# A change to a kernel

A Trainium2 kernel in raw Bass. Each change is traced through the code before it is run; then its result is given, and at the end why.

## The inputs

From the reference program:

~~~python
kernel_name = 'mk_pixart_seq_d2_seqx_r8_ae5c6a'
~~~

The reference program's inputs, by name, type and shape:

~~~text
x: float32 [4, 512, 128]
cond_1024: float32 [4, 128]
ctx_1024: float32 [4, 77, 128]
L0_xcond_ln_gamma: float32 [128]
L0_xcond_ln_beta: float32 [128]
L0_xcond_Wq: float32 [128, 128]
L0_xcond_Wk: float32 [128, 128]
L0_xcond_Wv: float32 [128, 128]
L0_xcond_router_W: float32 [384, 3]
L0_xcond_router_b: float32 [3]
L0_xcond_e_w1: float32 [3, 384, 256]
L0_xcond_e_b1: float32 [3, 256]
L0_xcond_e_w2: float32 [3, 256, 128]
L0_xcond_e_b2: float32 [3, 128]
L0_xcond_gate_w1: float32 [384, 128]
L0_xcond_gate_b1: float32 [128]
L0_xcond_gate_w2: float32 [128, 128]
L0_xcond_gate_b2: float32 [128]
L0_xcond_out_w: float32 [128, 128]
L0_xcond_out_b: float32 [128]
L1_xcond_W_mod: float32 [128, 768]
L1_xcond_b_mod: float32 [768]
L1_xcond_W_qkv: float32 [128, 384]
L1_xcond_b_qkv: float32 [384]
L1_xcond_W_proj: float32 [128, 128]
L1_xcond_b_proj: float32 [128]
L1_xcond_W_qc: float32 [128, 128]
L1_xcond_b_qc: float32 [128]
L1_xcond_W_kvc: float32 [128, 256]
L1_xcond_b_kvc: float32 [256]
L1_xcond_W_cproj: float32 [128, 128]
L1_xcond_b_cproj: float32 [128]
L1_xcond_W_mlp1: float32 [128, 512]
L1_xcond_b_mlp1: float32 [512]
L1_xcond_W_mlp2: float32 [512, 128]
L1_xcond_b_mlp2: float32 [128]
~~~

## The kernel

This version passes the check below. Parts that the changes do not touch are left out, as marked.

~~~python
from contextlib import ExitStack
import concourse.bass as bass
from concourse import mybir
ALU = mybir.AluOpType
ACT = mybir.ActivationFunctionType
AX_X = mybir.AxisListType.X
F32 = mybir.dt.float32
BF16 = mybir.dt.bfloat16
P = 128
NB = 4
C = 4
T = C * P
H = 128
S = 77
NH = 16
HD = H // NH
E = 3
G = 4
NG = NH // G
TILE = 32
KP = 96
SP_ = 96
ROW_M = 64
NZ = 7
# ... lines 25 to 27 left out
SELF_SCALE = float(HD) ** -0.5
PROTO_SCALE = float(H) ** -0.5
LAG = 6
RING = 8
F_G, F_WR, F_VP, F_HB, F_SHA, F_SCA, F_RB, F_N = 0, S, S + E, S + E + H, S + E + H + NZ, S + E + H + NZ + 1, \
    S + E + H + NZ + 2, S + E + H + NZ + 2 + E
HIDDEN = [2 * E] + list(range(2 * E))
B_SHM, B_SCM, B_VC, B_N = 0, 1, 2, 2 + NH * TILE
LOADS = {
    "w_first": {"Wq Wk Wv": 3 * H, "router_W": 3 * E, "W_kvc": 2 * H},
    "w_hidden": {"w1": 3 * NZ * H},
# ... lines 39 to 43 left out
    "over_front": {"gate_b2": H, "b_qkv v": H},
    "over_back": {"b_proj": H, "b_cproj": H, "b_mlp2": H},
}
WIDTHS = {load: sum(parts.values()) for load, parts in LOADS.items()}
ROWS = ["b1"] + (NZ - 1) * [""] + ["gamma", "beta", "b_mod"] + 5 * [""] + ["b_q", "b_k", "b_qc", "b_kc", "b_mlp1"] + \
# ... lines 49 to 54 stand in the diff
PLAN = [
    [["f:h0"], ["f:h1"], ["t:av", "f:h2"]],
    [["t:o3", "f:gate"], ["f:h3"], ["t:aT", "f:h4"]],
    [["a:m1/V", "t:proj"], ["f:e0", "a:m1/TASG"], ["f:h5"]],
    [["b:ln1"], ["f:h6"], ["f:h7", "f:e1"]],
    [["b:cT/V"], ["b:cT/TASG"], ["f:e2", "b:qc"]],
    [["a:o0"], ["a:m2/V", "f:ln1"], ["a:m2/TASG"]],
    [["f:xnT/V", "e:load"], ["f:xnT/TASG"], ["b:cn0"]],
    [["f:k"], ["f:q"], ["b:cn1"]],
    [["b:cm/V", "f:v"], ["b:cm/TASG"], ["e:fpar", "e:ln0"]],
    [["a:o1"], ["a:m3/V", "b:cs0"], ["b:cav0", "b:cs1"]],
    [["a:m3/TASG", "b:co0"], ["b:cav1", "b:cs2"], ["b:co1"]],
    [["b:cav2"], ["b:cs3", "e:nxT"], ["b:co2"]],
    [["b:cav3"], ["b:co3"], ["b:caT", "e:scores"]],
    [["a:o2", "b:cproj"], ["b:ln2"], ["e:wT", "n:m0/V"]],
    [["n:m0/TASG", "b:xT"], ["b:m0", "b:m1"], ["b:m2", "e:evT"]],
    [["b:m3"], ["e:router"], ["b:mlp", "e:probs"]],
# ... lines 72 to 79 left out
        step, _, engines = entry.partition("/")
        chain, step = step.split(":")
# ... lines 82 to 94 left out
        run(b, has_attn=0 <= b < NB, has_front=0 <= b + 1 < NB, has_back=0 <= b - 1 < NB)
def build(nc, a, out):
    ctx = ExitStack()
    with ctx:
        def sb(name, shape, dt=F32):
            return ctx.enter_context(nc.sbuf_tensor(name, shape, dt))
# ... lines 101 to 110 left out
        identb = sb("identb", [P, P], BF16)
# ... lines 112 to 115 left out
        fpar = sb("fpar", [P, F_N])
# ... lines 117 to 121 left out
        nxT = sb("nxT", [P, T])
# ... lines 123 to 126 left out
        wT = sb("wT", [P, T])
        evT = sb("evT", [P, T])
# ... lines 129 to 141 left out
        qS = sb("qS", [KP, NH, T], BF16)
        kS = sb("kS", [KP, NH, T], BF16)
        vS = sb("vS", [P, C, NH, TILE])
# ... lines 145 to 148 left out
        pT = sb("pT", [P, RING, T])
# ... lines 150 to 152 left out
        aT = oT
# ... lines 154 to 164 left out
        cT = sb("cT", [P, T])
# ... lines 166 to 168 left out
        qcS = sb("qcS", [KP, NH, T], BF16)
        cmx = sb("cmx", [P, C, NH])
        cmr = sb("cmr", [P, C, NH])
        cmp_ = sb("cmp", [P, C, 3, NH], BF16)
        cmrow = sb("cmrow", [3 * NH, T], BF16)
        cpT = sb("cpT", [SP_, G, T])
        crec = sb("crec", [P, C, G])
        can = sb("can", [P, C, NH, HD])
# ... lines 177 to 205 left out
        w1 = part("w1", 3, NZ, H)
# ... lines 207 to 212 left out
        kcp = within("z", 3 * NB * S // 2).bitcast(BF16).rearrange("p (j n) -> p j n", j=3)
        q_dram = nc.dram_tensor("q_parts", (3, P, T), BF16, kind="Internal").ap()
        k_dram = nc.dram_tensor("k_parts", (3, P, T), BF16, kind="Internal").ap()
        qc_dram = nc.dram_tensor("qc_parts", (3, P, T), BF16, kind="Internal").ap()
        m_dram = nc.dram_tensor("m_parts", (3 * G, T), BF16, kind="Internal").ap()
        cm_dram = nc.dram_tensor("cm_parts", (3 * NH, T), BF16, kind="Internal").ap()
# ... lines 219 to 225 stand in the diff
        FRONT_ACT = ["rexp", "tanh0", "tanh1", "gate"] + [f"tanh{z}" for z in range(2, NZ)]
        BACK_VEC = ["stats1", "aggr1", "xhat1", "n1", "nrest", "n2", "n3", "stats2", "aggr2", "xhat2"]
        BACK_POOL = ["eps1", "rstd1", "qrest", "qpart2", "qc_parts", "x1b", "w2g", "gbm", "eps2", "rstd2", "x2gb"]
        ATTN_POOL = ["wpg", "gbp", "x0gb"]
        HALF = 2 * len(RUNS) + 1
        per = {
            "x_loaded": 16, "fpar_loaded": 16, "q_kept": 16, "k_kept": 16, "half0": 16 * HALF, "half1": 16 * HALF,
            "front_filled": len(FRONT), "front_drained": len(FRONT), "front_vec": len(FRONT_VEC),
            "front_pool": len(FRONT_POOL), "front_act": len(FRONT_ACT),
            "nat_scored": NH * C, "nat_reduced": NH * C, "s_scored": NH * C, "exp_done": NH * C, "av_used": NH * C,
            "av_drained": NG, "m_vec": 4 * NG, "m_filled": NG, "m_drained": NG, "m_kept": 16 * NG,
            "m_placed": 16 * NG, "o_filled": len(OUT), "o_drained": len(OUT), "o_vec": NG, "v_placed": 1,
            "attn_pool": len(ATTN_POOL), "bpar_loaded": 16 * (3 + len(RUNS)), "back_filled": len(BACK),
            "back_drained": len(BACK), "back_vec": len(BACK_VEC), "back_pool": len(BACK_POOL), "qc_kept": 16,
            "qc_placed": 16 * len(RUNS), "cn_scored": NH, "cn_reduced": NH, "cm_kept": 16, "cm_placed": 16,
            "cs_scored": NH, "cexp_done": NH, "gelu_done": 1, "co_vec": NG, "y_stored": 16,
        }
        sem = {name: ctx.enter_context(nc.semaphore(name)) for name in per}
        def upto(name, b, k):
            return (b + 1) * per[name] + k
# ... lines 246 to 248 left out
        def after(engine, name, b, steps, step):
            engine.wait_ge(sem[name], upto(name, b, steps.index(step) + 1))
        FILLS = ["cols", "ctxT", "ctxhT", "wq0T", "kpT", "G", "vp", "kc", "vc", "hb", "rbias", "mod", "gates0",
                 "gates1", "ew2Ta", "ew2Tb", "w2oa", "w2ob", "b2o"]
        SETUP_VEC = ["stats", "aggr", "cols", "ctxT", "ctxhat", "condrep", "b2rep", "ctxhT", "wq0T", "kpT", "G",
                     "wr", "vp", "kcf", "kpart1", "krest", "kpart2", "kc_parts", "vc", "hb", "rbias", "silurep",
                     "mod", "gates0", "gates1", "ew2Ta", "ew2Tb", "w2oa", "w2ob", "b2o"]
        s_filled = ctx.enter_context(nc.semaphore("setup_filled"))
        s_vec = ctx.enter_context(nc.semaphore("setup_vec"))
        s_silu = ctx.enter_context(nc.semaphore("setup_silu"))
        s_rstd = ctx.enter_context(nc.semaphore("setup_rstd"))
        s_consts = ctx.enter_context(nc.semaphore("constants_ready"))
# ... lines 261 to 268 stand in the diff
            engine.wait_ge(s_vec, SETUP_VEC.index(step) + 1)
        def fill_bank(step):
            return ps[:, FILLS.index(step) % 8, :]
        loads = {
# ... lines 273 to 278 left out
            "front": [(over_front[:, :], a["over_front"].partition_broadcast(P)), (w_front[:, :], a["w_front"])],
            "rest": [(over_back[:, :], a["over_back"].partition_broadcast(P)), (w_back[:, :], a["w_back"])],
        }
        loaded = {w: ctx.enter_context(nc.semaphore(f"loaded_{w}")) for w in loads}
        def col(name, j=0, n=1):
            at = ROWS.index(name) + j
            return cols[:, at:at + n]
        def weights(engine, *when):
            for w in when:
                engine.wait_ge(loaded[w], 16 * len(loads[w]))
# ... lines 289 to 291 left out
            return t.unsqueeze(len(t.shape)).to_broadcast([*t.shape, n])
        def chunk(t, c):
            return t[:, c * P:(c + 1) * P]
# ... lines 295 to 301 stand in the diff
            begin(sp, ["x_loaded", "fpar_loaded", "q_kept", "k_kept", "half0", "half1", "m_kept", "m_placed",
                       "bpar_loaded", "qc_kept", "qc_placed", "cm_kept", "cm_placed", "y_stored"])
# ... lines 304 to 319 stand in the diff
                done = sem[f"half{half}"]
                for first, last, qpart, kpart in RUNS:
                    rows_t = slice(HD * first, HD * last)
                    sp.dma_start(qS[rows_t, heads, :], run_of(q_dram, qpart, last - first)[:, heads, :]
                                 ).then_inc(done, 16)
                    sp.dma_start(kS[rows_t, heads, :], run_of(k_dram, kpart, last - first)[:, heads, :]
                                 ).then_inc(done, 16)
                sp.dma_start(qS[ROW_M:ROW_M + 3, heads, :], kS[KP - 3:KP, 0:NH // 2, :]
                             ).then_inc(done, 16)
            def front(step, b):
                if step == "load":
# ... lines 331 to 336 stand in the diff
                                 ).then_inc(sem["fpar_loaded"], 16)
                if step == "k":
# ... lines 339 to 345 left out
            def attn(step, b):
                if step[0] == "m":
# ... lines 348 to 352 left out
                    sp.dma_start(qS[ROW_M:ROW_M + 3, g * G:g * G + G, :], m_dram.rearrange("(s h) n -> s h n", s=3)
                                 ).then_inc(sem["m_placed"], 16)
            def back(step, b, _):
                if step == "ln1":
                    after(sp, "back_drained", b - 1, BACK, "mlp")
                    sp.wait_ge(sem["cs_scored"], upto("cs_scored", b - 1, NH))
# ... lines 359 to 375 left out
                if step == "cm":
                    after(sp, "back_drained", b, BACK, "cm")
                    sp.dma_start(cm_dram, cmrow[:, :]).then_inc(sem["cm_kept"], 16)
# ... lines 379 to 381 left out
                if step == "mlp":
                    after(sp, "back_drained", b, BACK, "mlp")
# ... lines 384 to 394 left out
        def _(pool):
            begin(pool, ["front_pool", "back_pool", "attn_pool"])
            def const(ins, sem_=s_consts):
                ins.then_inc(sem_, 1)
            const(nc.gpsimd.memset(identf[:, :], 0.0))
            const(nc.gpsimd.memset(identb[:, :], 0.0))
            pool.wait_ge(s_consts, 2)
            for m in (identf, identb):
                const(nc.gpsimd.affine_select(out=m[:, :], in_=m[:, :], compare_op=ALU.not_equal, fill=1.0,
                                              base=0, pattern=[[-1, P]], channel_multiplier=1))
            const(nc.gpsimd.memset(minus_half[:, :], -0.5))
            pool.wait_ge(s_consts, CONSTS)
            def inv_sqrt(done, steps, b, var, eps, out_, name_eps, name_rstd):
                nc.gpsimd.tensor_scalar(out_, var, eps, None, ALU.add).then_inc(sem[done], 1)
                after(pool, done, b, steps, name_eps)
                nc.gpsimd.tensor_tensor(out_, out_, minus_half[:, :], ALU.pow).then_inc(sem[done], 1)
            drained(pool, "aggr")
# ... lines 412 to 428 stand in the diff
                    probs = lg[:, 3, :, :]
                    did(nc.gpsimd.tensor_tensor(rb[:, :, :], over(b2oB[:, 0, :], C), along(probs[:, :, 0], H), ALU.mult))
                    for e in (1, 2):
                        if e == 2:
                            after(pool, "front_pool", b, FRONT_POOL, "rb1")
                        did(nc.gpsimd.tensor_tensor(rt[:, :, :], over(b2oB[:, e, :], C), along(probs[:, :, e], H), ALU.mult))
# ... lines 435 to 439 left out
                if step == "k":
                    after(pool, "front_drained", b, FRONT, "k")
# ... lines 442 to 446 left out
            def back(step, b, _):
# ... lines 448 to 452 left out
                if step == "qc":
                    after(pool, "back_drained", b, BACK, "qc")
# ... lines 455 to 473 left out
            def fold(b):
# ... lines 475 to 478 left out
                ga = gates[:, bass.ds(b, 1), 0, :]
                did(nc.gpsimd.tensor_tensor(wpg[:, :].unsqueeze(1), wproj.unsqueeze(1), ga, ALU.mult))
# ... lines 481 to 488 stand in the diff
                        fold(b)
                    for place in places:
                        do_place(place, "G", {"front": front, "attn": lambda step, b: None, "back": back}, b)
            iterations(run)
        @block.scalar
        def _(act):
            begin(act, ["front_drained", "front_act", "exp_done", "av_drained", "m_drained", "o_drained",
# ... lines 496 to 507 stand in the diff
                if step == "nxT":
                    drain(nxT[:, :], fb, done, scale=col("gamma"), bias=col("beta"))
                if step == "scores":
                    after(act, "front_vec", b, FRONT_VEC, "pneg")
                    for c in range(C):
                        ins = nc.scalar.activation(pw[:, c, :], fb[:, c * (S + E):c * (S + E) + S], ACT.Exp,
                                                   bias=pm[:, 1, c:c + 1], scale=PROTO_SCALE,
                                                   accum_out=pm[:, 2, c:c + 1])
                    ins.then_inc(sem[done], 1)
                if step == "wT":
                    drain(wT[0:S, :], fb[0:S, :], done)
                if step == "evT":
                    drain(evT[:, :], fb, done)
                if step == "router":
                    after(act, "front_vec", b, FRONT_VEC, "lsub")
                    nc.scalar.activation(lg[:, 2, :, :], lg[:, 1, :, :], ACT.Exp).then_inc(sem["front_act"], 1)
# ... lines 524 to 529 stand in the diff
                    if n < NZ:
                        zi = HIDDEN[n]
                        drain(z[:, zi, :], fb, done, bias=fpar[:, F_HB + zi:F_HB + zi + 1])
                    if n:
                        after(act, done, b, FRONT, f"h{n - 1}")
                        if n > 2:
                            after(act, "front_vec", b, FRONT_VEC, f"silu{n - 3}")
                        else:
                            after(act, "front_vec", b - 1, FRONT_VEC, f"silu{NZ - 1}")
                        nc.scalar.activation(th[:, n % 2, :], z[:, HIDDEN[n - 1], :], ACT.Tanh, scale=0.5
                                             ).then_inc(sem["front_act"], 1)
                if step == "gate":
                    after(act, done, b, FRONT, "gate")
                    nc.scalar.activation(gz[:, :, :], gz[:, :, :], ACT.Tanh, scale=0.5).then_inc(sem["front_act"], 1)
                if step == "xnT":
                    drain(xnT[:, :], fb, done, scale=fpar[:, F_SCA:F_SCA + 1], bias=fpar[:, F_SHA:F_SHA + 1])
                if step in ("q", "k"):
# ... lines 547 to 550 left out
                    drain(whole[:, :], fb, done, bias=bias)
            def attn(step, b):
                if step == "av":
                    take(b, NG - 1)
                if step[0] == "m":
# ... lines 556 to 558 left out
                    drain(mrow[:, :], m_bank[0:3 * G, 0:T], "m_drained")
                if step == "aT":
                    after(act, "o_filled", b, OUT, "aT")
                    drain(aT[:, :], xb, "o_drained")
            def take(b, g):
                act.wait_ge(sem["av_used"], upto("av_used", b, G * C * (g + 1)))
                if g == 0:
                    after(act, "o_filled", b - 1, OUT, "proj")
                else:
# ... lines 568 to 573 stand in the diff
                if step == "cT":
                    drain(cT[:, :], bb, done)
                if step == "qc":
                    after(act, "qc_kept", b - 1, range(16), 15)
                    nc.scalar.activation(qcp[:, 0, :], bb, ACT.Identity, bias=col("b_qc"))
# ... lines 579 to 593 stand in the diff
                if step == "caT":
                    drain(caT[:, :], bb, done)
                if step == "xT":
                    drain(mT[:, :], bb, done, scale=bpar[:, B_SCM:B_SCM + 1], bias=bpar[:, B_SHM:B_SHM + 1])
                if step in ("m0", "m1", "m2", "m3"):
                    j = int(step[1])
                    if j == 0 and has_attn:
                        after(act, "front_filled", min(b + 2, NB - 1), FRONT, "e2")
                    drain(hm[:, j, :], bb, done, bias=col("b_mlp1", j))
                    if j == 3:
                        after(act, done, b, BACK, "m3")
                        flat = hm[:, :, :].rearrange("p j t -> p (j t)")
                        nc.scalar.activation(flat, flat, ACT.Gelu_apprx_tanh).then_inc(sem["gelu_done"], 1)
            def exps(b, s, pair):
                for hh in (2 * pair, 2 * pair + 1):
                    j = s * G + hh
                    act.wait_ge(sem["s_scored"], upto("s_scored", b, j + 1))
                    act.wait_ge(sem["av_used"], upto("av_used", b, j + 1 - RING))
                    nc.scalar.activation(pT[:, j % RING, :], sco[:, j % 2, :], ACT.Exp, scale=SELF_SCALE
                                         ).then_inc(sem["exp_done"], 1)
            def run(b, has_attn, has_front, has_back):
                engine = {"front": front, "attn": attn, "back": back}
                for s, places in enumerate(PLAN):
                    for n, place in enumerate(places):
                        if has_attn and n < 2:
                            exps(b, s, n)
                        if has_attn and n == 2 and s % C == 0 and s:
# ... lines 621 to 624 left out
        def _(dve):
            begin(dve, ["front_vec", "nat_reduced", "m_vec", "o_vec", "v_placed", "back_vec", "cn_reduced", "co_vec"])
            def zero(ins):
                ins.then_inc(s_vzeros, 1)
            def setup(ins):
# ... lines 630 to 636 stand in the diff
                ins = nc.vector.bn_stats(st[0:S, b, :], ctxn[0:S, b, :])
            setup(ins)
            drained(dve, "stats")
# ... lines 640 to 646 left out
            dve.wait_ge(s_rstd, 2)
            drained(dve, "aggr")
# ... lines 649 to 652 left out
            drained(dve, "cols")
# ... lines 654 to 672 left out
            drained(dve, "kcf")
            setup(nc.vector.tensor_copy(kcp[:, HI, :], kcf[:, :]))
            drained(dve, "kpart1")
            setup(nc.vector.tensor_tensor(kcf[:, :], kcf[:, :], kcp[:, HI, :], ALU.subtract))
            drained(dve, "krest")
            setup(nc.vector.tensor_copy(kcp[:, MID, :], kcf[:, :]))
            drained(dve, "kpart2")
# ... lines 680 to 714 left out
                                              fill_bank(step)[:, 0:n * H], half, None, ALU.mult))
            filled(dve, "b2o")
            weights(dve, "experts", "front", "rest")
# ... lines 718 to 729 stand in the diff
            drained(dve, "b2o")
            def stats(src, st_, mv_, done, steps, b, name):
                for c in range(C):
                    ins = nc.vector.bn_stats(st_[:, c, :], src[:, c, :])
                ins.then_inc(sem[done], 1)
                after(dve, done, b, steps, name)
                for c in range(C):
                    ins = nc.vector.bn_aggr(mv_[:, c, :], st_[:, c, :])
                ins.then_inc(sem[done], 1)
            def normalize(out_, src, mv_, rstd_, done):
                for c in range(C):
                    ins = nc.vector.tensor_scalar(out_[:, c, :], src[:, c, :], mv_[:, c, 0:1], rstd_[:, c:c + 1],
# ... lines 742 to 747 stand in the diff
                    after(dve, "front_vec", b, FRONT_VEC, name)
                if step in ("router", "gate", "e0", "e1", "e2", "v", "scores"):
                    after(dve, "front_filled", b, FRONT, step)
# ... lines 751 to 753 left out
                if step == "nxT":
                    after(dve, "front_pool", b, FRONT_POOL, "rstd")
                    normalize(xh, x, mv, rstd, "front_vec")
                if step == "scores":
                    dve.wait_ge(sem["fpar_loaded"], upto("fpar_loaded", b, 16))
                    sc = fb[:, 0:C * (S + E)].rearrange("p (c n) -> p c n", c=C)
                    did(nc.vector.reduce_max(pm[:, 0, :], sc[:, :, 0:S], AX_X))
                    did(nc.vector.tensor_tensor(lg[:, 0, :, :], sc[:, :, S:S + E], over(fpar[:, F_RB:F_RB + E], C), ALU.add))
                    wait("pmax")
                    did(nc.vector.tensor_scalar(pm[:, 1, :], pm[:, 0, :], -PROTO_SCALE, None, ALU.mult))
                if step == "wT":
                    after(dve, "front_drained", b, FRONT, "scores")
# ... lines 766 to 768 left out
                if step == "router":
                    nc.vector.tensor_tensor(lg[:, 1, :, :], fb[:, 0:C * E].rearrange("p (c e) -> p c e", c=C),
                                            lg[:, 0, :, :], ALU.add).then_inc(sem["front_drained"], 1)
                    after(dve, "front_drained", b, FRONT, "router")
# ... lines 773 to 782 left out
                if step == "gate":
                    nc.vector.tensor_tensor(gz[:, :, :], chunks(fb), over(BC["gate_b2"], C), ALU.add
                                            ).then_inc(sem["front_drained"], 1)
                if step in ("e0", "e1", "e2"):
# ... lines 787 to 789 left out
                    else:
                        after(dve, "front_drained", b, FRONT, f"e{e - 1}")
# ... lines 792 to 794 left out
                    ins.then_inc(sem["front_drained"], 1)
# ... lines 796 to 800 left out
                if step == "ln1":
                    after(dve, "front_drained", b, FRONT, "e2")
# ... lines 803 to 812 left out
                if step == "q":
                    after(dve, "front_drained", b, FRONT, "q")
# ... lines 815 to 819 left out
                if step == "v":
                    nc.vector.tensor_tensor(vst[:, :, :, :].rearrange("p c h d -> p c (h d)"), chunks(fb),
                                            over(BC["bv"], C), ALU.add).then_inc(sem["front_drained"], 1)
            def attn(step, b):
                if step[0] == "m":
# ... lines 825 to 827 left out
                    dve.wait_ge(sem["nat_reduced"], upto("nat_reduced", b, C * G * (g + 1)))
# ... lines 829 to 840 left out
                if step in ("o0", "o1", "o2", "o3"):
                    g = int(step[1])
                    after(dve, "o_filled", b, OUT, step)
                    bank = xb.rearrange("p (c g n) -> p c g n", c=C, g=G)
                    nc.vector.reciprocal(rec[:, :, :], bank[:, :, :, HD]).then_inc(sem["o_vec"], 1)
                    after(dve, "o_vec", b, range(NG), g)
                    nc.vector.tensor_tensor(an[:, :, g * G:(g + 1) * G, :], bank[:, :, :, 0:HD], along(rec[:, :, :], HD),
                                            ALU.mult).then_inc(sem["o_drained"], 1)
                if step == "proj":
                    after(dve, "o_filled", b, OUT, "proj")
                    after(dve, "attn_pool", b, ATTN_POOL, "x0gb")
# ... lines 852 to 857 stand in the diff
                    after(dve, "back_vec", b, BACK_VEC, name)
                done = "back_drained"
# ... lines 860 to 862 left out
                if step == "cT":
# ... lines 864 to 870 left out
                if step == "cm":
                    dve.wait_ge(sem["cn_reduced"], upto("cn_reduced", b, NH))
                    did(nc.vector.tensor_scalar(cmp_[:, :, 0, :], cmx[:, :, :], -1.0, None, ALU.mult))
# ... lines 874 to 880 left out
                if step[:2] == "co":
# ... lines 882 to 886 left out
                    nc.vector.tensor_tensor(can[:, :, g * G:(g + 1) * G, :], bank[:, :, :, 0:HD], along(crec[:, :, :], HD),
                                            ALU.mult).then_inc(sem[done], 1)
                if step == "cproj":
                    after(dve, "back_filled", b, BACK, "cproj")
                    after(dve, "back_pool", b, BACK_POOL, "x1b")
                    nc.vector.tensor_tensor(x2[:, :, :], chunks(bb), x1b[:, :, :], ALU.add).then_inc(sem[done], 1)
# ... lines 893 to 898 left out
                if step == "mlp":
                    after(dve, "back_filled", b, BACK, "mlp")
                    after(dve, "back_pool", b, BACK_POOL, "x2gb")
                    nc.vector.tensor_tensor(yo[:, :, :], chunks(bb), x2gb[:, :, :], ALU.add).then_inc(sem[done], 1)
# ... lines 903 to 906 left out
            def place_v(b):
                dve.wait_ge(sem["av_used"], upto("av_used", b - 1, NH * C))
                after(dve, "front_drained", b, FRONT, "v")
# ... lines 910 to 924 left out
        def _(pe):
# ... lines 926 to 928 left out
            def transposes(out_, ins_, ident):
                rows_ = ins_[0].shape[0]
                for c, t in enumerate(ins_):
                    last = nc.tensor.transpose(out_[0:t.shape[1], c * rows_:(c + 1) * rows_], t, ident[0:rows_, 0:rows_])
                return last
            def fill(step):
                n = FILLS.index(step)
                if n >= 8:
                    drain_of = {"kc": "kcf"}.get(FILLS[n - 8], FILLS[n - 8])
                    drained(pe, drain_of)
# ... lines 939 to 941 left out
            pe.wait_ge(s_consts, CONSTS)
# ... lines 943 to 946 left out
            drained(pe, "ctxhat")
# ... lines 948 to 950 left out
            drained(pe, "ctxT")
            filled_by(mm(fill("kpT")[:, 0:NB * S], wqkv0[:, 1, :], ctxT[:, :, :].rearrange("p b s -> p (b s)"),
                         start=True, stop=True))
            drained(pe, "kpT")
# ... lines 955 to 960 left out
            drained(pe, "ctxhT")
# ... lines 962 to 982 left out
            drained(pe, "silurep")
# ... lines 984 to 989 left out
            weights(pe, "experts")
            filled_by(transposes(fill("ew2Ta"), [ew2[:, j, :] for j in range(4)], identf))
            filled_by(transposes(fill("ew2Tb"), [ew2[:, j, :] for j in (4, 5)], identf))
            for step, blocks, drain_of in (("w2oa", (0, 1, 2, 3), "ew2Ta"), ("w2ob", (4, 5), "ew2Tb")):
                drained(pe, drain_of)
# ... lines 995 to 998 left out
            bank = fill("b2o")
            for e in range(E):
                ins = mm(chunk(bank, e), b2rep[:, e, :], outw, start=True, stop=True)
# ... lines 1002 to 1014 stand in the diff
                if step == "scores":
                    pe.wait_ge(sem["fpar_loaded"], upto("fpar_loaded", b, 16))
                    for c in range(C):
                        ins = mm(fb[:, c * (S + E):(c + 1) * (S + E)], chunk(nxT, c), fpar[:, F_G:F_G + S + E],
                                 start=True, stop=True)
                if step == "wT":
                    after(pe, "front_vec", b, FRONT_VEC, "pnorm")
                    ins = transposes(fb, [pw[:, c, :] for c in range(C)], identf)
                if step == "evT":
                    ins = mm(fb, fpar[0:KP, F_VP:F_VP + H], wT[0:KP, :], start=True, stop=True)
                if step == "router":
                    for c in range(C):
                        ins = mm(fb[:, c * E:(c + 1) * E], chunk(evT, c), wr[:, 1, :], start=True, stop=True)
                if step[0] == "h":
                    zi = HIDDEN[int(step[1])]
                    mm(fb, w1[:, 0, zi, :], nxT[:, :], start=True, stop=False)
                    ins = mm(fb, w1[:, 1, zi, :], evT[:, :], start=False, stop=True)
# ... lines 1032 to 1048 left out
            def attn(step, b):
# ... lines 1050 to 1058 left out
                if step in ("o0", "o1", "o2", "o3"):
# ... lines 1060 to 1067 left out
                    transposes(xb, [chunk(oT, c) for c in range(C)], identf).then_inc(sem["o_filled"], 1)
                if step == "aT":
                    after(pe, "o_drained", b, OUT, "o3")
                    transposes(xb, [an[:, c, :, :].rearrange("p h d -> p (h d)") for c in range(C)], identf
                               ).then_inc(sem["o_filled"], 1)
                if step == "proj":
                    after(pe, "o_drained", b, OUT, "aT")
                    after(pe, "attn_pool", b, ATTN_POOL, "wpg")
                    for c in range(C):
# ... lines 1077 to 1082 stand in the diff
                    if first == 0:
                        pe.wait_ge(sem["qc_placed"], upto("qc_placed", b, 16 * len(RUNS)))
                        pe.wait_ge(sem["bpar_loaded"], upto("bpar_loaded", b, per["bpar_loaded"]))
                    for h in range(first, first + 8):
                        if h < first + 2:
                            before = (b + 1, C * (slot + LAG) + 3 + h - first) if has_attn else (b, NH * C)
# ... lines 1089 to 1091 left out
                        for c in range(C):
                            ins = mm(nat[:, h % 2, c * S:(c + 1) * S], chunk(qcS[:, h, :], c), kcS[:, h, :],
# ... lines 1094 to 1096 left out
                if step[:2] == "cs":
# ... lines 1098 to 1101 left out
                    for h in range(g * G, g * G + G):
                        if h < g * G + 2:
                            before = (b + 1, G * slot + 3 + h - g * G) if has_attn else (b, NH * C)
# ... lines 1105 to 1107 left out
                        mm(sco[0:S, h % 2, :], kcS[:, h, :], qcS[:, h, :], start=True, stop=True
                           ).then_inc(sem["cs_scored"], 1)
                    return
# ... lines 1111 to 1117 stand in the diff
                if step == "qc":
# ... lines 1119 to 1132 stand in the diff
                    ins = transposes(bb, [can[:, c, :, :].rearrange("p h d -> p (h d)") for c in range(C)], identf)
                if step == "cproj":
                    for c in range(C):
                        ins = mm(chunk(bb, c), chunk(caT, c), wcproj, start=True, stop=True)
                if step == "xT":
                    after(pe, "back_vec", b, BACK_VEC, "xhat2")
                    ins = transposes(bb, [bxh[:, c, :] for c in range(C)], identf)
                if step in ("m0", "m1", "m2", "m3"):
                    ins = mm(bb, chunk(wm1, int(step[1])), mT[:, :], start=True, stop=True)
                if step == "mlp":
                    after(pe, "gelu_done", b, range(1), 0)
                    after(pe, "back_pool", b, BACK_POOL, "gbm")
                    for c in range(C):
                        for j in range(4):
                            ins = mm(chunk(bb, c), chunk(hm[:, j, :], c), w2g[:, j, :], start=j == 0, stop=j == 3)
# ... lines 1148 to 1158 left out
            def scores(b, s, pair, has_back):
# ... lines 1160 to 1162 left out
                for hh in (2 * pair, 2 * pair + 1):
                    j, h = s * G + hh, g * G + hh
                    pe.wait_ge(sem["exp_done"], upto("exp_done", b, j - 1))
                    if has_back and pair == 0 and s - 1 in CS_SLOTS:
                        heads = G * (NG - CS_SLOTS[::-1].index(s - 1))
                        pe.wait_ge(sem["cexp_done"], upto("cexp_done", b - 1, heads - 1 + hh))
# ... lines 1169 to 1247 left out
~~~

## The check

Each version is built for the chip and then run in the instruction-level simulator with its race detector on. The run must end, and the outputs must be finite and agree with the reference within bounds. A version can fail by a data race, a semaphore race, a deadlock, NaN or inf, wrong values, a read of memory that it has not written, or a refusal by the build. The simulator fills memory that was never written with NaN and refuses most reads of bytes that still belong to an earlier tile.

## Change 1, to the kernel above

~~~diff
--- before.py
+++ after.py
@@ -49,6 +49,9 @@
     3 * [""] + ["cond"] + (NB - 1) * [""] + ["e_b2"] + (E - 1) * [""]
 FRONT = ["nxT", "scores", "wT", "evT", "router", "h0", "h1", "h2", "gate", "h3", "h4", "e0", "h5", "h6", "e1", "e2",
          "xnT", "k", "q", "v"]
+EARLY = FRONT[:FRONT.index("h0")]
+FRONT_LOOSE = ["h1", "h2", "gate", "h3", "h4", "e0", "h5", "h6", "e1", "e2", "q", "v"]
+BACK_LOOSE = ["m1", "m2", "m3"]
 BACK = ["cT", "qc", "cm"] + [f"{w}{g}" for g in range(NG) for w in ("cav", "co")] + \
     ["caT", "cproj", "xT", "m0", "m1", "m2", "m3", "mlp"]
 OUT = ["o0", "o1", "o2", "o3", "aT", "proj"]
@@ -219,7 +222,15 @@
         kc_dram = nc.dram_tensor("kc_parts", (3, P, NB * S), BF16, kind="Internal").ap()
         ps = ctx.enter_context(nc.psum_tensor("ps", [P, 8, T], F32))
         nat, sco, avb = ps[:, 0:2, :], ps[:, 2:4, :], ps[:, 4, :]
-        xb, fb, bb = ps[:, 5, :], ps[:, 6, :], ps[:, 7, :]
+        xb, chain_banks = ps[:, 5, :], ps[:, 6:8, :]
+        def front_alternates(step, b):
+            return b - (2 if step in EARLY else 1) <= 0
+        def front_bank(step, b):
+            return chain_banks[:, FRONT.index(step) % 2 if front_alternates(step, b) else 0, :]
+        def back_bank(step, b):
+            return chain_banks[:, (BACK.index(step) + 1) % 2 if b >= NB - 2 else 1, :]
+        def cross_tile(h, has_attn):
+            return cpT[:, h % G, :] if has_attn or h < G else pT[:, h % RING, :]
         FRONT_VEC = ["stats", "aggr", "xhat", "pmax", "lg0", "pneg", "prec", "pnorm", "lmax", "lsub", "lsum", "lrec",
                      "probs"] + [f"silu{z}" for z in range(NZ)] + ["gated", "x0", "stats1", "aggr1", "xhat1", "qrest", "qpart2", "q_parts"]
         FRONT_POOL = ["eps", "rstd", "rb0", "rt1", "rb1", "rt2", "rb2", "eps1", "rstd1", "krest", "kpart2", "k_parts"]
@@ -261,8 +272,8 @@
         s_zeros = ctx.enter_context(nc.semaphore("zeros_ready"))
         s_vzeros = ctx.enter_context(nc.semaphore("vector_zeros_ready"))
         kc_kept = ctx.enter_context(nc.semaphore("kc_kept"))
-        CONSTS, ZEROS = 5, 4
-        VZEROS = 9
+        CONSTS, ZEROS = 5, 6
+        VZEROS = 7
         def filled(engine, step):
             engine.wait_ge(s_filled, FILLS.index(step) + 1)
         def drained(engine, step):
@@ -295,7 +306,6 @@
         def chunks(t):
             return t.rearrange("p (c h) -> p c h", c=C)
         m_bank = xb.bitcast(BF16)
-        cm_bank = bb.bitcast(BF16)
         block = ctx.enter_context(nc.Block())
         @block.sync
         def _(sp):
@@ -304,16 +314,17 @@
             for w, pairs in loads.items():
                 for dst, src in pairs:
                     sp.dma_start(dst, src).then_inc(loaded[w], 16)
-            drained(sp, "kc_parts")
-            sp.dma_start(kc_dram.rearrange("j p n -> p j n"), kcp[:, :, :]).then_inc(kc_kept, 16)
-            sp.wait_ge(kc_kept, 16)
-            sp.wait_ge(s_zeros, ZEROS)
-            drained(sp, "b2o")
-            sp.wait_ge(s_vzeros, VZEROS)
+            def keep_context():
+                drained(sp, "kc_parts")
+                sp.dma_start(kc_dram.rearrange("j p n -> p j n"), kcp[:, :, :]).then_inc(kc_kept, 16)
             def run_of(parts, first, n):
                 return parts[first:first + n].rearrange("j (d h) n -> (j d) h n", h=NH)
             def place_half(b, half):
                 heads = slice(half * NH // 2, (half + 1) * NH // 2)
+                if b == 0:
+                    sp.wait_ge(s_zeros, ZEROS)
+                    sp.wait_ge(s_vzeros, VZEROS)
+                    sp.wait_ge(kc_kept, 16)
                 sp.wait_ge(sem["s_scored"], upto("s_scored", b - 1, NH * C // 2 * (half + 1)))
                 sp.wait_ge(sem["q_kept"], upto("q_kept", b, 16))
                 sp.wait_ge(sem["k_kept"], upto("k_kept", b, 16))
@@ -331,6 +342,9 @@
                     after(sp, "front_vec", b - 1, FRONT_VEC, "x0")
                     sp.dma_start(x[:, :, :], a["x"][bass.ds(b, 1)].rearrange("o (p c) h -> p (o c) h", c=C)
                                  ).then_inc(sem["x_loaded"], 16)
+                if step == "fpar" and b == 0:
+                    keep_context()
+                    drained(sp, "b2o")
                 if step == "fpar":
                     after(sp, "front_drained", b - 1, FRONT, "xnT")
                     sp.dma_start(fpar[:, :], fpar_all[:, bass.ds(b, 1), :].rearrange("p o n -> p (o n)")
@@ -412,17 +426,25 @@
             nc.gpsimd.tensor_scalar(rstd[0:S, :], mv[0:S, :, 1], 1e-6, None, ALU.add).then_inc(s_rstd, 1)
             pool.wait_ge(s_rstd, 1)
             nc.gpsimd.tensor_tensor(rstd[0:S, :], rstd[0:S, :], minus_half[0:S, :], ALU.pow).then_inc(s_rstd, 1)
+            pool.wait_ge(s_rstd, 2)
+            const(nc.gpsimd.memset(cpT[2 * TILE:KP, :, :], 0.0), s_zeros)
+            pool.wait_ge(s_zeros, 1)
             const(nc.gpsimd.memset(kcS[0:KP, :, :], 0.0), s_zeros)
             const(nc.gpsimd.memset(kS[0:KP, :, :].bitcast(F32), 0.0), s_zeros)
-            pool.wait_ge(s_zeros, 2)
+            const(nc.gpsimd.memset(qcS[0:KP, :, :].bitcast(F32), 0.0), s_zeros)
+            pool.wait_ge(s_zeros, 4)
             const(nc.gpsimd.memset(kcS[ROW_M:ROW_M + 3, :, :], 1.0), s_zeros)
             const(nc.gpsimd.memset(kS[ROW_M:ROW_M + 3, :, :], 1.0), s_zeros)
+            pool.wait_ge(s_zeros, ZEROS)
             def front(step, b):
                 def did(ins):
                     ins.then_inc(sem["front_pool"], 1)
                 if step == "ln0":
                     after(pool, "front_vec", b, FRONT_VEC, "aggr")
                     inv_sqrt("front_pool", FRONT_POOL, b, mv[:, :, 1], 1e-5, rstd[:, :], "eps", "rstd")
+                if step == "probs" and b == 0:
+                    weights(pool, "front", "rest")
+                    drained(pool, "b2o")
                 if step == "probs":
                     after(pool, "front_vec", b, FRONT_VEC, "probs")
                     after(pool, "front_vec", b - 1, FRONT_VEC, "x0")
@@ -481,8 +503,6 @@
                 did(nc.gpsimd.tensor_tensor(gbp[:, :].unsqueeze(1), BC["bproj"].unsqueeze(1), ga, ALU.mult))
                 after(pool, "attn_pool", b, ATTN_POOL, "gbp")
                 did(nc.gpsimd.tensor_tensor(x0gb[:, :, :], x0[:, :, :], over(gbp[:, :], C), ALU.add))
-            weights(pool, "front", "rest")
-            drained(pool, "b2o")
             def run(b, has_attn, has_front, has_back):
                 for s, places in enumerate(PLAN):
                     if s == 3 and has_attn:
@@ -496,12 +516,10 @@
                         "back_drained", "cexp_done", "gelu_done"])
             drained(act, "cols")
             nc.scalar.activation(silc[:, :], col("cond", 0, NB), ACT.Silu).then_inc(s_silu, 1)
-            drained(act, "b2o")
-            act.wait_ge(kc_kept, 16)
-            act.wait_ge(s_vzeros, VZEROS)
             def drain(out_, in_, done, **kw):
                 nc.scalar.activation(out_, in_, ACT.Identity if kw else ACT.Copy, **kw).then_inc(sem[done], 1)
             def front(step, b):
+                fb = front_bank(step, b) if step in FRONT else None
                 done = "front_drained"
                 if step in FRONT:
                     after(act, "front_filled", b, FRONT, step)
@@ -524,6 +542,9 @@
                 if step[0] == "h":
                     n = int(step[1])
                     if n == 0:
+                        if b == 0:
+                            drained(act, "b2o")
+                            act.wait_ge(kc_kept, 16)
                         if b >= 3:
                             after(act, "back_filled", b - 3, BACK, "mlp")
                         after(act, "fpar_loaded", b, range(16), 15)
@@ -568,6 +589,7 @@
                     after(act, "o_filled", b, OUT, f"o{g - 1}")
                 drain(oT[:, :], avb, "av_drained")
             def back(step, b, has_attn):
+                bb = back_bank(step, b) if step in BACK else None
                 done = "back_drained"
                 if step in BACK:
                     after(act, "back_filled", b, BACK, step)
@@ -579,15 +601,15 @@
                     drain(qcf[:, :], bb, done, bias=col("b_qc"))
                 if step == "cm":
                     act.wait_ge(sem["cm_kept"], upto("cm_kept", b - 1, 16))
-                    drain(cmrow[:, :], cm_bank[0:3 * NH, 0:T], done)
+                    drain(cmrow[:, :], bb.bitcast(BF16)[0:3 * NH, 0:T], done)
                 if step[:2] == "cs":
                     g = int(step[2])
                     for hh in range(G):
                         i = g * G + hh
                         act.wait_ge(sem["cs_scored"], upto("cs_scored", b, i + 1))
-                        if hh == 0:
+                        if hh == 0 and (has_attn or g == 0 or g == 3):
                             after(act, "back_filled", b if g else b - 1, BACK, f"cav{(g - 1) % NG}")
-                        nc.scalar.activation(cpT[0:S, i % G, :], sco[0:S, i % 2, :], ACT.Exp, scale=SELF_SCALE
+                        nc.scalar.activation(cross_tile(i, has_attn)[0:S, :], sco[0:S, i % 2, :], ACT.Exp, scale=SELF_SCALE
                                              ).then_inc(sem["cexp_done"], 1)
                 if step[:3] == "cav":
                     drain(coT[:, :], bb, done)
@@ -630,7 +652,10 @@
                 ins.then_inc(s_vec, 1)
             zero(nc.vector.memset(fpar_all[:, :, :], 0.0))
             zero(nc.vector.memset(bpar_all[:, :, :], 0.0))
-            dve.wait_ge(s_vzeros, 2)
+            zero(nc.vector.memset(vS[:, :, :, :], 0.0))
+            zero(nc.vector.memset(wT[2 * TILE:KP, :], 0.0))
+            zero(nc.vector.memset(qS[0:KP, :, :].bitcast(F32), 0.0))
+            dve.wait_ge(s_vzeros, 5)
             vc_all = bpar_all[:, :, B_VC:B_N].rearrange("p b (h n) -> p b h n", n=TILE)
             weights(dve, "ctx")
             for b in range(NB):
@@ -718,12 +743,6 @@
             zero(nc.vector.tensor_scalar(gw2, gw2, 0.5, None, ALU.mult))
             setup(nc.vector.tensor_tensor(b2oB[:, :, :], fill_bank("b2o")[:, 0:E * H].rearrange("p (e h) -> p e h", e=E),
                                           over(bout, E), ALU.add))
-            zero(nc.vector.memset(vS[:, :, :, :], 0.0))
-            zero(nc.vector.memset(wT[2 * TILE:KP, :], 0.0))
-            zero(nc.vector.memset(cpT[2 * TILE:KP, :, :], 0.0))
-            zero(nc.vector.memset(qS[0:KP, :, :].bitcast(F32), 0.0))
-            zero(nc.vector.memset(qcS[0:KP, :, :].bitcast(F32), 0.0))
-            dve.wait_ge(s_vzeros, VZEROS - 1)
             nc.vector.memset(vc_all[:, :, :, HD], 1.0)
             zero(nc.vector.memset(vS[:, :, :, HD], 1.0))
             dve.wait_ge(s_vzeros, VZEROS)
@@ -742,6 +761,7 @@
                                                   ALU.subtract, ALU.mult)
                 ins.then_inc(sem[done], 1)
             def front(step, b):
+                fb = front_bank(step, b) if step in FRONT else None
                 def did(ins):
                     ins.then_inc(sem["front_vec"], 1)
                 def wait(name):
@@ -852,6 +872,7 @@
                     after(dve, "y_stored", b - 1, range(16), 15)
                     nc.vector.tensor_tensor(x1[:, :, :], chunks(xb), x0gb[:, :, :], ALU.add).then_inc(sem["o_drained"], 1)
             def back(step, b, _):
+                bb = back_bank(step, b) if step in BACK else None
                 def did(ins):
                     ins.then_inc(sem["back_vec"], 1)
                 def wait(name):
@@ -1002,13 +1023,14 @@
             filled_by(ins)
             weights(pe, "front", "rest")
             drained(pe, "b2o")
-            pe.wait_ge(s_zeros, ZEROS)
             pe.wait_ge(s_vzeros, VZEROS)
             def front(step, b):
+                fb = front_bank(step, b) if step in FRONT else None
                 if step not in FRONT:
                     return
                 n = FRONT.index(step)
-                pe.wait_ge(sem["front_drained"], upto("front_drained", b, n))
+                loose = front_alternates(step, b) and step in FRONT_LOOSE
+                pe.wait_ge(sem["front_drained"], upto("front_drained", b, n - loose))
                 if step in ("nxT", "xnT"):
                     after(pe, "front_vec", b, FRONT_VEC, "xhat" if step == "nxT" else "xhat1")
                     ins = transposes(fb, [xh[:, c, :] for c in range(C)], identf)
@@ -1077,6 +1099,7 @@
                         ins = mm(chunk(xb, c), chunk(aT, c), wpg[:, :], start=True, stop=True)
                     ins.then_inc(sem["o_filled"], 1)
             def back(step, b, has_attn):
+                bb = back_bank(step, b) if step in BACK else None
                 if step[:2] == "cn":
                     first = 8 * int(step[2])
                     slot = CN_SLOTS[int(step[2])]
@@ -1111,7 +1134,12 @@
                 if step not in BACK:
                     return
                 n = BACK.index(step)
-                pe.wait_ge(sem["back_drained"], upto("back_drained", b, n))
+                loose = b >= NB - 2 and step in BACK_LOOSE
+                pe.wait_ge(sem["back_drained"], upto("back_drained", b, n - loose))
+                if step == "cT" and b == 0:
+                    pe.wait_ge(sem["front_drained"], upto("front_drained", 2, len(EARLY)))
+                if b == NB - 2:
+                    after(pe, "front_drained", NB - 1, FRONT, "v")
                 if step == "cT":
                     after(pe, "back_vec", b, BACK_VEC, "xhat1")
                     ins = transposes(bb, [bxh[:, c, :] for c in range(C)], identf)
@@ -1119,14 +1147,14 @@
                     ins = mm(bb, wqc, cT[:, :], start=True, stop=True)
                 if step == "cm":
                     after(pe, "back_vec", b, BACK_VEC, "n3")
-                    ins = transposes(cm_bank, [cmp_[:, c, :, :].rearrange("p s h -> p (s h)") for c in range(C)], identb)
+                    ins = transposes(bb.bitcast(BF16), [cmp_[:, c, :, :].rearrange("p s h -> p (s h)") for c in range(C)], identb)
                 if step[:3] == "cav":
                     g = int(step[3])
                     for hh in range(G):
                         h = g * G + hh
                         pe.wait_ge(sem["cexp_done"], upto("cexp_done", b, h + 1))
                         ins = mm(bb[TILE * hh:TILE * (hh + 1), :], bpar[0:KP, B_VC + h * TILE:B_VC + (h + 1) * TILE],
-                                 cpT[:, h % G, :], start=True, stop=True)
+                                 cross_tile(h, has_attn)[0:KP, :], start=True, stop=True)
                 if step in ("co0", "co1", "co2", "co3"):
                     ins = transposes(bb, [chunk(coT, c) for c in range(C)], identf)
                 if step == "caT":
~~~

### Trace

1. Hunks in order.
- Adds `EARLY` (five steps, nxT to router), `FRONT_LOOSE` and `BACK_LOOSE`.
- Replaces `fb`/`bb` by `chain_banks` (PSUM banks 6 and 7), selected by `front_bank` and `back_bank`. `cross_tile` selects cpT or pT.
- `ZEROS` goes 4 to 6 and `VZEROS` 9 to 7. `cm_bank` goes away.
- SP: the kc store moves to `keep_context`, and the zero waits move to `place_half` at b == 0.
- Pool: memsets of cpT and qcS arrive, and the weights and b2o waits move to "probs".
- ACT: the b2o and kc_kept waits move to h0, the s_vzeros wait goes away, the exp goes to `cross_tile`, and the cav wait becomes conditional.
- DVE: the memsets of vS, wT and qS move to the top.
- PE: loses the s_zeros wait, gains `loose` waits on front_drained and back_drained, and gains fences at cT and at b == 2.

2. Constants. s_vzeros gets two par memsets, then vS, wT and qS: 5, which matches `dve.wait_ge(s_vzeros, 5)`. The gw2 scale makes 6 and the vS ones column 7, which equals VZEROS. s_zeros gets cpT 1, kcS, kS and qcS up to 4, and the two ones rows up to 6, which equals ZEROS. Both agree.

3. Do front and back ever share a bank? Run b does front b+1, early front b+2 and back b-1. Early steps alternate for block <= 2 (run <= 0), and other front steps for block <= 1 (run <= 0). The first back work, block 0, is in run 1. Its cT waits front_drained >= 3*20+5 = 65, so every early fill of block 2 is drained. Back alternates for block 2 (run 3), when no front is left, and waits for v of block 3. The two chains do not collide.

4. PE no longer waits for s_zeros. kS and qS are read after half0/half1, and SP issues those at b == 0 only after `sp.wait_ge(s_zeros, ZEROS)` and the s_vzeros wait. cpT is read after cexp_done, long after that chain. The initial zeroing is ordered for these buffers.

5. cross_tile without attention (back block 3): h 0..3 use cpT, h 4..7 pT slots 4..7, h 8..11 slots 0..3, h 12..15 slots 4..7 again. Slots 4..7 are reused in g = 3, and `g == 3` keeps the wait for cav2, which follows cav1 on PE. pT rows 77..95 hold finite self-attention exps. Are the old readers of pT finished? ACT's `take` waits for all of av_used first. This closes.

6. BACK_LOOSE: m1, m2 and m3 wait one count less. The drains of m0..m3 are all on ACT, so their increments come in queue order (the Trainium skill's PSUM page calls ScalarE's queue strict FIFO). m2 overwrites m0's bank after m0's count. mlp is strict. The back side is sound.

7. FRONT_LOOSE, with indices: h0 5, h1 6, h2 7, gate 8, h3 9, h4 10, e0 11, h5 12, h6 13, e1 14, e2 15, xnT 16, k 17, q 18, v 19. Bank is index % 2. The PE wait is `upto("front_drained", b, n - loose)`. front_drained is incremented by two engines: ACT for the h steps, xnT, k and q; DVE for gate, e0, e1, e2 and v. A loose fill leaves two drains open at once, so does a count still name a step?

8. h1 and h2: open drains on ACT only. h1 waits 5 and h2 waits 6, which name router and h0. Fine.

9. gate and h3: h3 waits 8, meant as h2's drain (bank 1, same as h3). DVE's gate drain could supply the eighth count if it precedes ACT's h2 drain. DVE may be held behind tanh1, which ACT issues after h2's drain, but the silu lines are left out. This pair stays open.

10. e0, h5 and h6, taken for b = 0 in run -1, where in slots 2 and 3 neither attention nor back work exists, so PE runs only the front there.
- base = upto(0, 0) = 20. PE fills e0 (bank 1) after 20+10.
- h5 (12, bank 0) waits 20+11, meaning h4 drained; e0's drain may be pending on DVE.
- h5 filled: ACT's drain waits only `after(act, "front_filled", b, FRONT, step)`, and for n = 5 nothing else printed stands before `drain(z[:, zi, :], fb, done, ...)`. Neither front_drained of e0 nor a DVE count after e0 is asked for.
- h6 (13, bank 1) waits 20+12. The twelfth increment may be e0's by DVE or h5's by ACT.
- If it is h5's, PE's `mm(fb, w1[:, 0, zi, :], nxT[:, :], start=True, ...)` writes bank 1 while DVE still reads e0 out of bank 1.

11. Could another edge order e0's drain before h5's? ACT's waits after the h4 drain are for h3 and silu1, and after the h5 drain for h4 and silu2; ACT's gate step needs only gate. None of those printed waits names e0. PE's h5 branch waits on nothing from DVE beyond the count. Before the change, h5 waited 20+12-0 with e0 included, so the two increments were serial. The loose wait removes exactly that edge.

12. The same ambiguity may reach DVE's `after(dve, "front_drained", b, FRONT, f"e{e - 1}")` at e1: whether count 12 can come from h5 there rests on left-out silu lines. At h7, ACT's wait for count 14, meant as h6, can have e1's increment among its fourteen. For k, q and v the open drains before each wait are ACT's, so that tail is less exposed.

13. Which form appears first? In usual timing e0's single DVE add, begun earlier, ends before PE fills h5 and ACT drains it, so the bytes of bank 1 may well be free when h6 writes. The ambiguity of the counter does not depend on that timing: ACT and DVE increment front_drained unordered, and PE's wait at 32 can be met by either. The conflict on bank 1 is the consequence and needs one particular schedule. Values would then normally be right, and no cycle of waits arises. Forecast: a semaphore race on front_drained around e0/h5/h6, with a PSUM data race as the next most likely report.

Verdict before the run: it fails with a semaphore race (chance of passing: 12 in 100).

### Result

The version failed with a semaphore race.

~~~text
SemaphoreRace: Activation (I-662) increments semaphore 107:front_drained from 32 to 33 and is not ordered after PE (I-3834)'s wait for it >= 32, which can be met by DVE (I-2210) (incremented it to 32) and also by this update: on hardware the wait may pass after either.
~~~

## Trying a fix

Step 10 found it: PE's wait for 32 is h6's, 20+12; DVE's update to 32 is e0's, Activation's to 33 is h5's. A strict h5 orders h5's drain after e0's.

~~~diff
--- before.py
+++ after.py
@@ -51,5 +51,5 @@
          "xnT", "k", "q", "v"]
 EARLY = FRONT[:FRONT.index("h0")]
-FRONT_LOOSE = ["h1", "h2", "gate", "h3", "h4", "e0", "h5", "h6", "e1", "e2", "q", "v"]
+FRONT_LOOSE = ["h1", "h2", "gate", "h3", "h4", "e0", "h6", "e1", "e2", "q", "v"]
 BACK_LOOSE = ["m1", "m2", "m3"]
 BACK = ["cT", "qc", "cm"] + [f"{w}{g}" for g in range(NG) for w in ("cav", "co")] + \
~~~

PE now fills h5 only at 32, so e0 precedes h5's drain, and both waits for 32 count e0. The later h6 drain shares ACT's queue with h5. ACT's gate wait orders h3 after gate; gate after h2, e0 after h4 and e1 after h6 likely rest on left-out silu waits. No cycle arises, since e0 needs nothing from h5. A later hidden fault in the moved setup or the back chain remains possible, but a pass is favoured. Chance of passing: 77 in 100.

The patched version passed the check.

The pass confirms that a strict h5 closes the fault. It is a cure: only h5's fill waits longer, giving up its overlap with e0's drain, and the other eleven steps of `FRONT_LOOSE` stay loose. The forecast's orders of gate after h2, e0 after h4 and e1 after h6 rest on left-out silu lines; the check accepts them, but the edge is not shown. The patched version was not run on a chip. A strict h6 was not run either: PE would then fill e1 only after 33, with e0 and h5 both drained, and DVE waits for that fill before its wait for 32. So on a chip that wait would not pass ahead of e0.

## Why change 1 failed

Where every increment is 1 and the waiting engine does not already know the counted ones complete, an increment that a wait for at least a count did not count is safe only when ordered after the wait or after the increments counted; that is the check's rule. With `n - loose` the one open drain must therefore follow that wait, or follow the drain before it by a shared engine or another edge. Before the change the full n protected these lines: e0 was drained before h5 was filled.

A chip can meet the fault: if h5's increment supplies the count, h6 can write chain bank 1 while DVE still reads e0 there, which the Trainium skill's PSUM page lists as a `PSUM_COLLISION` with wrong reads (not run).

The trace in hindsight. The forecast was right. Step 10 decided it, with step 11 naming the edge that the loose wait removed. Step 9 left gate and h3 open; the patched version keeps both loose and passes, so the check sees no race there, though the left-out silu lines hide the edge that would put gate after h2. Of step 12, the doubt at h7 is not borne out, since the patched version keeps e1 loose and passes. The runs do not show bank 1 being overwritten, nor step 13's expectation of normally right values. That step's "single DVE add" for e0 is wrong: its drain, in left-out lines, is four `scalar_tensor_tensor` instructions, one per chunk, so its timing is unsupported.

To carry over. When a wait on a shared drain counter is loosened by one, check which engines make the drains left open together: where they differ and nothing orders the uncounted increment after the counted ones or after the wait, the count no longer names a step, so keep the wait strict at that hand-off or add an edge that orders the two.
